# A change to a kernel

A Trainium2 kernel in raw Bass. Each change is traced through the code before it is run; then its result is given, and at the end why.

## The inputs

From the reference program:

~~~python
kernel_name = 'mk_macaron_d1_jaxref_r4_9c28f5'
_drawn_inputs = setup_inputs
def setup_inputs(seed: int=0):
    np.random.seed(seed)
    _w = jnp.asarray
    def _L0_attn_setup():
        import jax, jax.numpy as jnp
        import numpy as np
        E = 256
        HID = 256
        H = 16
        D = HID // H
        ROPE_BASE = 10000.0
        def _rope(t):
            S = t.shape[2]
            inv_freq = 1.0 / ROPE_BASE ** (jnp.arange(0, D, 2, dtype=jnp.float32) / D)
            ang = jnp.arange(S, dtype=jnp.float32)[:, None] * inv_freq[None, :]
            cos, sin = (jnp.cos(ang), jnp.sin(ang))
            t1, t2 = (t[..., 0::2], t[..., 1::2])
            r1 = t1 * cos - t2 * sin
            r2 = t1 * sin + t2 * cos
            return jnp.stack([r1, r2], axis=-1).reshape(t.shape).astype(t.dtype)
        key = jax.random.key(seed)
        ks = jax.random.split(key, 7)
        sc_in = 1.0 / np.sqrt(E)
        sc_hid = 1.0 / np.sqrt(HID)
        return {'x': jax.random.normal(ks[0], (2, 512, E), dtype=jnp.float32), 'Wq': jax.random.normal(ks[1], (HID, E), dtype=jnp.float32) * sc_in, 'Wk': jax.random.normal(ks[2], (HID, E), dtype=jnp.float32) * sc_in, 'Wv': jax.random.normal(ks[3], (HID, E), dtype=jnp.float32) * sc_in, 'bv': jax.random.normal(ks[4], (HID,), dtype=jnp.float32) * sc_in, 'Wo': jax.random.normal(ks[5], (E, HID), dtype=jnp.float32) * sc_hid, 'bo': jax.random.normal(ks[6], (E,), dtype=jnp.float32) * sc_hid}
    _L0_attn_in = _L0_attn_setup()
    def _L0_ffn_setup():
        import jax, jax.numpy as jnp
        import numpy as np
        import math
        BETA = 0.9
        THRESHOLD = 1.0
        NUM_STEPS = 5
        ALPHA = 2.0
        @jax.custom_vjp
        def spike_fn(u):
            return (u > 0).astype(u.dtype)
        def _spike_fwd(u):
            return (spike_fn(u), u)
        def _spike_bwd(u, g):
            s = jnp.pi / 2.0 * ALPHA * u
            return (g * (ALPHA / 2.0) / (1.0 + s * s),)
        spike_fn.defvjp(_spike_fwd, _spike_bwd)
        key = jax.random.key(seed)
        k1, k2, k3 = jax.random.split(key, 3)
        n_embd = 256
        x = jax.random.normal(k1, (4, 512, n_embd), dtype=jnp.float32)
        W_fc = jax.random.normal(k2, (4 * n_embd, n_embd), dtype=jnp.float32) / math.sqrt(n_embd)
        W_proj = jax.random.normal(k3, (n_embd, 4 * n_embd), dtype=jnp.float32) / math.sqrt(4 * n_embd)
        return {'x': x, 'W_fc': W_fc, 'W_proj': W_proj}
    _L0_ffn_in = _L0_ffn_setup()
    _d = {'L0_attn_x': _L0_attn_in['x'], 'L0_attn_Wq': _L0_attn_in['Wq'], 'L0_attn_Wk': _L0_attn_in['Wk'], 'L0_attn_Wv': _L0_attn_in['Wv'], 'L0_attn_bv': _L0_attn_in['bv'], 'L0_attn_Wo': _L0_attn_in['Wo'], 'L0_attn_bo': _L0_attn_in['bo'], 'L0_ffn_W_fc': _L0_ffn_in['W_fc'], 'L0_ffn_W_proj': _L0_ffn_in['W_proj']}
    _x0 = _d['L0_attn_x']
    _d['L0_attn_x'] = jax.random.normal(jax.random.fold_in(jax.random.key(seed), 1), (2, 2048, 256), dtype=_x0.dtype)
    del _x0
    return _d
def setup_inputs(seed=0):
    import zlib
    import numpy as np
    out = dict(_drawn_inputs(seed))
    spreads = {}
    factors = {}
    for name, (base, spread) in spreads.items():
        noise = np.random.default_rng([zlib.crc32(name.encode()), seed]).standard_normal(out[name].shape)
        drawn = base * np.exp(spread * noise) if base else spread * noise
        out[name] = jnp.asarray(drawn.astype(out[name].dtype))
    for name, factor in factors.items():
        out[name] = (out[name] * factor).astype(out[name].dtype)
    return out
~~~

## The kernel

This version passes the check below. Parts that the changes do not touch are left out, as marked.

~~~python
import concourse.bass as bass
from concourse import mybir
from contextlib import ExitStack
F32 = mybir.dt.float32
F32R = mybir.dt.float32r
BF16 = mybir.dt.bfloat16
ALU = mybir.AluOpType
ACT = mybir.ActivationFunctionType
AX = mybir.AxisListType
P = 128
E = 256
EC = E // P
F = 1024
FC = F // P
B = 2
S = 2048
TOK = B * S
CH = 512
T = CH // P
NC = TOK // CH
# ... lines 21 to 29 left out
LAG = 3
# ... lines 31 to 35 left out
def ffn_phase(nc, first, src, dst, w, io, shared):
    tag = "a" if first else "c"
    with ExitStack() as ctx:
# ... lines 39 to 42 left out
        def sem(name):
            return ctx.enter_context(nc.semaphore(f"{name}_{tag}"))
# ... lines 45 to 47 left out
        ident, identb = sb("ident", [P, P]), sb("identb", [P, P], BF16)
        bias = sb("bias", [P, E])
        xin = sb("xin", [P, T, E])
        xn = sb("xn", [P, T, E])
        xT_hi, xT_lo = sb("xT_hi", [P, EC, CH], F32R), sb("xT_lo", [P, EC, CH], F32R)
        mT_hi, mT_lo = sb("mT_hi", [P, EC, CH], F32R), sb("mT_lo", [P, EC, CH], F32R)
        stats, mv, ln = sb("stats", [P, T, 6]), sb("mv", [P, T, 2]), sb("ln", [P, 6, T])
        relu, hsq = sb("relu", [P, 2, CH]), sb("hsq", [P, 2, CH])
        h_hi, h_lo = sb("h_hi", [P, HB, CH], F32R), sb("h_lo", [P, HB, CH], F32R)
        y = sb("y", [P, EC, CH])
        mem, part = sb("mem", [P, 2, EC, CH]), sb("part", [P, EC, CH])
        count = sb("count", [P, EC, CH], BF16)
        xres = sb("xres", [P, T, E])
        xsum = sb("xsum", [P, T, E])
        if first:
            xm = sb("xm", [P, T, E])
            mstats, mmv, mln = sb("mstats", [P, T, 6]), sb("mmv", [P, T, 2]), sb("mln", [P, 6, T])
# ... lines 65 to 67 left out
            qkT = sb("qkT", [P, 12, CH], BF16)
# ... lines 69 to 72 left out
            split = list(zip(("up", "down", "qkv"), staged, (up_hi, down_hi, proj_hi), (up_lo, down_lo, proj_lo)))
        else:
            ain = sb("ain", [P, T, E])
            xb, x2 = sb("xb", [P, T, E]), sb("x2", [P, T, E])
            split = [("o", sb("stage_o", [P, EC * E])[:, :], proj_hi, proj_lo)]
        tps, yps = pb("tps", [P, EC, CH]), pb("yps", [P, EC, CH])
        ups, gps = pb("ups", [P, 2, CH]), pb("gps", [P, 2, CH])
        gpsb = [gps[:, g, :].bitcast(BF16) for g in range(2)]
        counts = tps[:, 0, :].bitcast(BF16)
        norm_steps = ("stats", "aggr", "var", "std", "rec", "sq", "err", "fix", "rstd", "norm", "T", "hi", "evac")
        names = ["w_in_" + n for n, _, _, _ in split]
        names += ["const_in", "w_hi", "w_lo", "identb_ok", "x_in", "res_in", "up_done", "relu_done", "hi_done",
                  "sq_done", "lo_done", "down_done", "y_evac", "spike", "count_T", "sum_done", "sum_out"]
        names += ["pre_" + n for n in norm_steps]
        if first:
            names += ["mid_" + n for n in norm_steps]
            names += ["qk_done", "qk_evac", "v_done", "v_evac", "v_out", "rope_mul", "rope_done",
                      "p0_done", "p1_done", "rest_done", "p2_done", "fill_done", "fill_evac", "qkT_out0", "qkT_out1"]
# ... lines 91 to 101 stand in the diff
            return ap[bass.ds(c * CH, CH), :].rearrange("(t p) e -> p t e", p=P)
        def wait(eng, name, value):
            if not isinstance(value, int) or value > 0:
                eng.wait_ge(s[name], value)
# ... lines 106 to 112 stand in the diff
                body(it, lambda k: True)
            for n in range(hi, end):
                body(n, lambda k: 0 <= n - k < NC)
        block = ctx.enter_context(nc.Block())
        @block.sync
        def _(sp):
            def load_weight(i):
                name, st, _, _ = split[i]
                sp.dma_start(st.rearrange("p (c n) -> p c n", n=w[name].shape[1]),
                             w[name].rearrange("(c p) n -> p c n", p=P)).then_inc(s["w_in_" + name], 16)
            if first:
                sp.dma_start(xin[:, :, :], rows(src, 0)).then_inc(s["x_in"], 16)
                load_weight(0)
            else:
                sp.dma_start(ain[:, :, :], rows(io["attn"], 0)).then_inc(s["a_in"], 16)
                load_weight(0)
                sp.dma_start(xin[:, :, :], rows(src, 0)).then_inc(s["x_in"], 16)
            sp.dma_start(ident[:, :], w["ident"]).then_inc(s["const_in"], 16)
            sp.dma_start(bias[:, :], w["bv" if first else "bo"].partition_broadcast(P)).then_inc(s["const_in"], 16)
            if first:
                for tab, name in ((cosb, "cos"), (sinb, "sin")):
                    sp.dma_start(tab[:, :, :, :], w[name].rearrange("(t p) (k i) -> p t k i", p=P, k=2))\
                      .then_inc(s["const_in"], 16)
                load_weight(1)
                load_weight(2)
            def hold(name, value):
                if not isinstance(value, int) or value > 0:
# ... lines 140 to 160 stand in the diff
                        hold("x2_out", 16 * (it - 1))
                    sp.dma_start(xres[:, :, :], rows(src if first else io["x2"], it - 2)).then_inc(s["res_in"], 16)
# ... lines 163 to 178 stand in the diff
            wait(sp, "sum_out", 16 * NC)
            if first:
                wait(sp, "v_out", 16 * NC)
                wait(sp, "qkT_out0", 48 * NC)
                wait(sp, "qkT_out1", 48 * NC)
            else:
                wait(sp, "x2_out", 16 * NC)
        @block.scalar
        def _(act):
# ... lines 188 to 196 stand in the diff
                if i in (0, T):
                    wait(act, f"qkT_out{i // T}", 48 * c)
# ... lines 199 to 204 stand in the diff
                    wait(act, "fill_done", FILLS * (c - 1) + 2 * t + 2)
                    act.activation(parts[:, t, 0, :], rq[:, t, :], ACT.Copy).then_inc(s["p0_done"], 1)
                else:
                    wait(act, "rest_done", T * c + t + 1)
                    act.activation(parts[:, t, 1, :], rest[:, t, :], ACT.Copy).then_inc(s["p1_done"], 1)
            def body(it, has):
                for f in range(FC):
                    if f == LAG and has(1):
# ... lines 213 to 221 stand in the diff
                        wait(act, "sq_done", n - 1)
                        act.activation(relu[:, f % 2, :], ups[:, f % 2, :], ACT.Relu).then_inc(s["relu_done"], 1)
                    if has(-1) and f == 7:
                        wait(act, "up_done", FC * it + FC)
                        high("pre", it + 1, xT_hi)
                    if has(0):
# ... lines 228 to 240 stand in the diff
                            if f % 2 == 1 and has(k):
                                part(it - k, i // 2, which)
                        k, i = turn_of("qkv", f)
                        if f % 2 == 0 and has(k):
                            c, t = it - k, i // 2
                            wait(act, "qk_done", T * c + t + 1)
                            wait(act, "rope_done", 2 * (T * (c - 1) + t + 1))
                            act.activation(qk[:, t, :], gps[:, 0, :], ACT.Copy).then_inc(s["qk_evac"], 1)
# ... lines 249 to 254 stand in the diff
                if name in ("up", "o"):
# ... lines 256 to 263 stand in the diff
        def _(dve):
            def norm_stats(which, c, x, st, m, l):
                for t in range(T):
                    dve.bn_stats(st[:, t, :], x[:, t, :]).then_inc(s[which + "_stats"], 1)
                wait(dve, which + "_stats", T * c + T)
                dve.sem_inc(passed_dve, 1)
                for t in range(T):
                    dve.bn_aggr(m[:, t, :], st[:, t, :]).then_inc(s[which + "_aggr"], 1)
                wait(dve, which + "_aggr", T * c + T)
                dve.tensor_scalar(l[:, 0, :], m[:, :, 1], EPS, None, ALU.add).then_inc(s[which + "_var"], 1)
            def norm(which, c, x, o, m, l):
                wait(dve, which + "_std", c + 1)
                dve.reciprocal(l[:, 2, :], l[:, 1, :]).then_inc(s[which + "_rec"], 1)
                wait(dve, which + "_rec", c + 1)
                dve.tensor_tensor(l[:, 3, :], l[:, 2, :], l[:, 2, :], ALU.mult).then_inc(s[which + "_sq"], 1)
                wait(dve, which + "_sq", c + 1)
                dve.tensor_tensor(l[:, 4, :], l[:, 3, :], l[:, 0, :], ALU.mult).then_inc(s[which + "_err"], 1)
                wait(dve, which + "_err", c + 1)
                dve.tensor_scalar(l[:, 5, :], l[:, 4, :], -0.5, 1.5, ALU.mult, ALU.add).then_inc(s[which + "_fix"], 1)
                wait(dve, which + "_fix", c + 1)
                dve.tensor_tensor(l[:, 3, :], l[:, 2, :], l[:, 5, :], ALU.mult).then_inc(s[which + "_rstd"], 1)
                wait(dve, which + "_rstd", c + 1)
                wait(dve, which + "_T", c)
                for t in range(T):
# ... lines 288 to 296 stand in the diff
                    step, what = (k - 1) // 3, (k - 1) % 3
                    cur, sign, above = (y, 1.0, ALU.is_gt) if step == 0 else (mem[:, (step - 1) % 2], -1.0, ALU.is_lt)
                    cur = cur[:, :, :] if step == 0 else cur
                    if k == 0:
                        wait(dve, "y_evac", c + 1)
# ... lines 302 to 309 left out
                    elif what == 1:
                        dve.scalar_tensor_tensor(out=mem[:, step % 2], in0=cur, scalar=sign * THRESHOLD,
                                                 in1=part[:, :, :], op0=above, op1=ALU.subtract)\
# ... lines 313 to 317 left out
            def sum_(c):
                wait(dve, "count_T", c + 1)
                wait(dve, "res_in", 16 * (c + 1))
                wait(dve, "sum_out", 16 * c)
                dve.scalar_tensor_tensor(out=xsum[:, :, :].rearrange("p t e -> p (t e)"), in0=counts,
                                         scalar=0.5 / STEPS, in1=xres[:, :, :].rearrange("p t e -> p (t e)"),
                                         op0=ALU.mult, op1=ALU.add).then_inc(s["sum_done"], 1)
            def attn_sum(c):
                wait(dve, "o_done", c + 1)
                wait(dve, "xb_done", c + 1)
                wait(dve, "x2_out", 16 * c)
                dve.tensor_tensor(x2[:, :, :].rearrange("p t e -> p (t e)"), gps[:, :, :].rearrange("p g n -> p (g n)"),
                                  xb[:, :, :].rearrange("p t e -> p (t e)"), ALU.add).then_inc(s["x2_done"], 1)
# ... lines 331 to 338 stand in the diff
                    if f != LAG and has(k):
                        before = sum(SPIKES[x % FC] for x in range(LAG, f + FC * (f < LAG)))
                        spikes(it - k, before, before + SPIKES[f])
                    if has(0):
                        n = it * FC + f
                        wait(dve, "sq_done", n + 1)
                        wait(dve, "hi_done", n + 1)
# ... lines 346 to 371 stand in the diff
                            c, t = it - q, i // 2
                            wait(dve, "p1_done", T * c + t + 1)
                            dve.tensor_tensor(parts[:, t, 2, :], rest[:, t, :], parts[:, t, 1, :], ALU.subtract)\
                               .then_inc(s["p2_done"], 1)
                        q, i = turn_of("v", f)
                        if has(q):
                            c, t = it - q, i // 2
                            wait(dve, "v_done", T * c + t + 1)
                            wait(dve, "v_out", 16 * c)
                            dve.tensor_tensor(v[:, t, :], gps[:, 0, 0:E], bias[:, :], ALU.add).then_inc(s["v_evac"], 1)
            def split_low(i):
                _, st, hi, lo = split[i]
                dve.wait_ge(s["w_hi"], i + 1)
                dve.tensor_tensor(lo[:, :, :].rearrange("p c n -> p (c n)"), st,
                                  hi[:, :, :].rearrange("p c n -> p (c n)").bitcast(F32), ALU.subtract)\
                   .then_inc(s["w_lo"], 1)
            if first:
                wait(dve, "x_in", 16)
                norm_stats("pre", 0, xin, stats, mv, ln)
                split_low(0)
# ... lines 392 to 401 stand in the diff
                split_low(2)
                wait(dve, "const_in", CONSTS)
            pipeline(dve, body)
        @block.gpsimd
        def _(pool):
            def rope(c, t, half):
                n = 2 * (T * c + t) + half
                if half == 0:
# ... lines 410 to 412 left out
                def table(tab):
                    return tab[:, bass.ds(T * c + t, 1), :, :].rearrange("p o k i -> p (o k) i").unsqueeze(2)\
                        .broadcast_to([P, 2, H, D // 2])
                wait(pool, "rope_done", n - 1)
                pool.sem_inc(passed, 1)
                for m, tab in enumerate((sinb, cosb) if half else (cosb, sinb)):
                    pool.tensor_tensor(prod[:, 2 * half + m, :].rearrange("p (k h i) -> p k h i", k=2, h=H),
# ... lines 420 to 423 left out
                pool.tensor_tensor(o[:, :, :, half], p4[:, 2 * half], p4[:, 2 * half + 1],
                                   ALU.add if half else ALU.subtract).then_inc(s["rope_done"], 1)
            def add_bias(c):
                wait(pool, "x_in", 16 * (c + 1))
                wait(pool, "x2_done", c)
                pool.tensor_tensor(xb[:, :, :], xin[:, :, :], bias[:, :].unsqueeze(1).broadcast_to([P, T, E]), ALU.add)\
                    .then_inc(s["xb_done"], 1)
            def body(it, has):
                for f in range(FC):
                    if has(0):
                        n = it * FC + f
# ... lines 435 to 438 left out
                    if first:
                        k, i = turn_of("rope", f)
                        if has(k):
                            rope(it - k, i // 2, i % 2)
                        k, i = turn_of("rest", f)
                        if f % 2 == 0 and has(k):
                            c, t = it - k, i // 2
                            wait(pool, "p0_done", T * c + t + 1)
# ... lines 447 to 459 stand in the diff
            def up(it, f):
                n = it * FC + f
                if f == 0:
                    wait(pe, "pre_evac", it + 1)
                wait(pe, "relu_done", n - 1)
                for i, (wt, x, c) in enumerate([(a, b, c) for c in range(EC) for a, b in
                                                ((up_hi, xT_hi), (up_hi, xT_lo), (up_lo, xT_hi))]):
                    last = pe.matmul(ups[:, f % 2, :], wt[:, c, f * P:(f + 1) * P], x[:, c, :],
                                     start=(i == 0), stop=(i == 3 * EC - 1))
                last.then_inc(s["up_done"], 1)
            def down(it, f):
                if f == 0:
                    wait(pe, "y_evac", it)
                    if first and isinstance(it, int) and it == 0:
                        wait(pe, "w_lo", 2)
                wait(pe, "lo_done", it * FC + f + 1)
                for c in range(EC):
                    for i, (wt, h) in enumerate(((down_hi, h_hi), (down_hi, h_lo), (down_lo, h_hi))):
# ... lines 478 to 487 stand in the diff
                for t in range(T):
                    for k in range(EC):
                        last = pe.transpose(counts[:, t * E + k * P:t * E + (k + 1) * P],
                                            count[:, k, t * P:(t + 1) * P], identb[:, :])
                last.then_inc(s["count_T"], 1)
            def fill(c, i):
                t, half = divmod(i, 2)
                if half == 0:
                    wait(pe, "p2_done", T * c + t + 1)
                wait(pe, "fill_evac", FILLS * c + i)
                for b in range(FB):
                    a, blk = divmod(FB * half + b, 4)
                    last = pe.transpose(gpsb[1][:, b * P:(b + 1) * P], parts[:, t, a, blk * P:(blk + 1) * P],
                                        identb[:, :])
                last.then_inc(s["fill_done"], 1)
            def project(out, t, c0, c1):
                for i, (wt, x, c) in enumerate([(a, b, c) for c in range(EC) for a, b in
                                                ((proj_hi, mT_hi), (proj_hi, mT_lo), (proj_lo, mT_hi))]):
                    last = pe.matmul(out, x[:, c, t * P:(t + 1) * P], wt[:, c, c0:c1],
                                     start=(i == 0), stop=(i == 3 * EC - 1))
                return last
            def qkv(c, i):
                t = i // 2
                if i == 0:
                    wait(pe, "mid_evac", c + 1)
                if i % 2 == 0:
                    wait(pe, "v_evac", T * c + t)
                    project(gps[:, 0, :], t, 0, 2 * E).then_inc(s["qk_done"], 1)
                else:
                    wait(pe, "qk_evac", T * c + t + 1)
# ... lines 518 to 525 stand in the diff
                    last = project(gps[:, t // 2, (t % 2) * E:(t % 2 + 1) * E], t, 0, E)
                last.then_inc(s["o_done"], 1)
            def body(it, has):
                for f in range(FC):
                    if f > 0 and has(0):
                        up(it, f)
# ... lines 532 to 554 stand in the diff
                    if f == 6 and has(-1):
# ... lines 556 to 574 stand in the diff
                wait(pe, "w_lo", 1)
            pipeline(pe, body)
def attention_phase(nc, w, io):
    with ExitStack() as ctx:
        def sb(name, shape, dt=F32):
            return ctx.enter_context(nc.sbuf_tensor(name, shape, dt))
        def pb(name, shape, dt=F32):
            return ctx.enter_context(nc.psum_tensor(name, shape, dt))
        def sem(name):
            return ctx.enter_context(nc.semaphore(name))
        KB = S // P
        NJ = S // CH
# ... lines 587 to 589 left out
        qT = [sb(f"qT{p}", [P, NJ, G, CH], BF16) for p in range(2)]
# ... lines 591 to 593 left out
        probs = sb("probs", [P, PBUF, G, CH])
        ident, identb = sb("ident_b", [P, P]), sb("identb_b", [P, P], BF16)
# ... lines 596 to 600 left out
        osum = sb("osum", [P, CH])
        denom = sb("denom", [P, T * G])
        att = sb("att", [P, T, G * D])
        s_ps = [pb(f"s_ps{p}", [P, 2, CH]) for p in range(2)]
        m_ps = pb("m_ps", [P, 2, CH])
        o_ps = pb("o_ps", [P, CH])
        t_ps = pb("t_ps", [P, CH])
        const_in, const_ok, ones_ok = sem("const_in_b"), sem("const_ok_b"), sem("ones_ok")
        qk_in = [sem(f"qk_in{p}") for p in range(2)]
        vs_in = [sem(f"vs_in{p}") for p in range(2)]
        v_ready, s_done, exp_done, diag_done, pv_done = (sem(n) for n in (
            "v_ready", "s_done", "exp_done", "diag_done", "pv_done"))
        max_done, max_read, neg_done, neg_step, neg_turned, neg_out, shift_in = (sem(n) for n in (
            "max_done", "max_read", "neg_done", "neg_step", "neg_turned", "neg_out", "shift_in"))
        neg_zero = sem("neg_zero")
        passed = sem("passed_b")
        o_read, o_turned, denom_done, att_done, att_out = (sem(n) for n in (
# ... lines 618 to 625 left out
        UNITS = [(j, t, h, k, CH if k < j else P * (t + 1))
                 for j in range(NJ) for t in range(T) for h in range(G) for k in range(j + 1)]
        MAX_FROM, MAX_TO = -20, 20
        def place_units():
# ... lines 630 to 634 left out
            slots, done, full, u = {}, 0, 0, 0
            for s, r in zip(range(MAX_FROM, MAX_TO), room):
                full += r * sum(cost) / sum(room)
                slots[s] = []
                while u < len(UNITS) and (done + cost[u] / 2 <= full):
                    slots[s].append(u)
                    done += cost[u]
# ... lines 642 to 673 left out
        def wait(eng, sem, value):
            if not isinstance(value, int) or value > 0:
                eng.wait_ge(sem, value)
        def preceding(dn, j):
            return (dn, j - 1) if j else (dn - 1, NJ - 1)
        def exists(i, dn):
            return not isinstance(i, int) or 2 * i + dn < B * NG
        def steps(eng, body):
            turn = [(dn, j) for dn in range(2) for j in range(NJ)][2:] + [(2, 0), (2, 1)]
            body(0, 0, 0, False)
            body(0, 0, 1, False)
            with eng.Fori(0, PAIRS - 1) as i:
                for dn, j in turn:
                    body(i, dn, j, False)
            for dn, j in turn[:-2]:
# ... lines 689 to 694 left out
        def _(sp):
            sp.dma_start(ident[:, :], w["ident"]).then_inc(const_in, 16)
            sp.dma_start(mask[:, :], w["mask"]).then_inc(const_in, 16)
            def load(i, dn, terms):
                tok, row = place(i, dn)
                p = dn % 2
                for m in terms:
                    q, k = (io["qkT"][a, bass.ds(row + first, G * D), bass.ds(tok, S)] for a, first in
                            ((QS[m], 0), (KS[m], E)))
                    for j in range(NJ):
                        sp.dma_start(qT[p][D * m:D * (m + 1), j, :, :],
                                     q[:, j * CH:(j + 1) * CH].rearrange("(h d) t -> d h t", d=D))\
                          .then_inc(qk_in[p], 16)
                    sp.dma_start(kT[p][D * m:D * (m + 1), :, :], k.rearrange("(h d) t -> d h t", d=D))\
                      .then_inc(qk_in[p], 16)
                    if m == 0:
                        sp.dma_start(v_in[p][:, :, :], io["v"][bass.ds(tok, S), bass.ds(row, G * D)]
                                     .rearrange("(k p) n -> p k n", p=P)).then_inc(vs_in[p], 16)
            def shift(i, dn, j):
                n = 2 * i + dn
                sp.wait_ge(neg_out, step_no(n, j) + 1)
                for a in range(3):
                    sp.dma_start(qT[dn % 2][KR + a:KR + a + 1, j, :, :],
                                 shiftT[a * G * T:(a + 1) * G * T, :]).then_inc(shift_in, 16)
            def body(i, dn, j, final):
                n = 2 * i + dn
                if j < 3 and exists(i, dn + 1):
                    if j == 0 and (dn > 0):
                        sp.wait_ge(s_done, exp_units(n, 0, 0))
                        sp.wait_ge(v_ready, n)
# ... lines 725 to 733 left out
            def store(i, dn, j):
                tok, row = place(i, dn)
                sp.wait_ge(att_done, step_no(2 * i + dn, j) + 1)
                sp.dma_start(io["attn"][bass.ds(tok + j * CH, CH), bass.ds(row, G * D)]
# ... lines 738 to 742 left out
            steps(sp, body)
            sp.wait_ge(att_out, 16 * NJ * B * NG)
        @block.gpsimd
        def _(pool):
# ... lines 747 to 753 left out
            def body(i, dn, j, final):
                n = 2 * i + dn
                for a in range(T):
                    pool.wait_ge(exp_done, FREE_S + exp_units(n, j, T * j + a + 1))
                    tile = probs[:, (T * j + a) % PBUF, :, P * a:P * (a + 1)]
                    pool.sem_inc(passed, 1)
# ... lines 760 to 763 left out
        def _(act):
            act.sem_inc(exp_done, FREE_S)
            act.wait_ge(const_in, 32)
            act.activation(identb[:, :], ident[:, :], ACT.Copy).then_inc(const_ok, 1)
            act.activation(maskb[:, :], mask[:, :], ACT.Copy).then_inc(const_ok, 1)
            def widen(i, dn):
                act.wait_ge(vs_in[dn % 2], 16 * (i + dn // 2 + 1))
                act.activation(v_w[dn % 2][:, :, :, 0:D].rearrange("p k h d -> p (k h) d"),
                               v_in[dn % 2][:, :, :].rearrange("p k (h d) -> p (k h) d", d=D), ACT.Copy)\
                    .then_inc(v_ready, 1)
            def read_sum(i, dn, j):
# ... lines 775 to 777 left out
                act.activation(osum[:, :], o_ps[:, :], ACT.Copy).then_inc(o_read, 1)
            def body(i, dn, j, final):
                n = 2 * i + dn
                for b in range(T * j + T):
                    off = max(0, b - T * j) * P
                    act.wait_ge(pv_done, key_blocks(n, j, b) + 1)
                    for hp in range(2):
                        act.wait_ge(s_done, exp_units(n, j, b) + hp + 1)
                        act.activation(probs[:, b % PBUF, 2 * hp:2 * hp + 2, off:CH], s_ps[hp][:, :, off:CH], ACT.Exp)\
# ... lines 787 to 797 left out
        def _(dve):
            dve.sem_inc(max_read, FREE_M)
# ... lines 800 to 807 left out
            def negate(i, dn, j, k):
# ... lines 809 to 814 left out
                elif k == 1:
# ... lines 816 to 818 left out
                elif k == 2:
                    dve.wait_ge(neg_step, 4 * t + 2)
                    dve.tensor_tensor(negrest[:, :], negmax[:, :], negparts[:, 0, :], ALU.subtract).then_inc(neg_step, 1)
                elif k == 3:
                    dve.wait_ge(neg_step, 4 * t + 3)
                    dve.tensor_copy(negparts[:, 1, :], negrest[:, :]).then_inc(neg_step, 1)
                else:
                    dve.wait_ge(neg_step, 4 * t + 4)
                    dve.tensor_tensor(negparts[:, 2, :], negrest[:, :], negparts[:, 1, :], ALU.subtract)\
# ... lines 828 to 866 left out
        def _(pe):
            pe.sem_inc(pv_done, FREE_P)
            def find(i, dn, u):
# ... lines 870 to 875 left out
                mm = pe.matmul(m_ps[:, u % 2, 0:width], q, kT[dn % 2][0:KR, h, k * CH:k * CH + width],
# ... lines 877 to 887 left out
            def turn_sum(i, dn, j, final=False):
# ... lines 889 to 896 left out
                for t in range(T):
                    mm = pe.transpose(t_ps[:, t * P:(t + 1) * P], osum[:, t * P:(t + 1) * P], ident[:, :])
                mm.then_inc(o_turned, 1)
            def scores(i, dn, j, b, hp):
# ... lines 901 to 905 left out
                for h in range(2):
                    mm = pe.matmul(s_ps[hp][:, h, off:CH], kT[dn % 2][0:KC, 2 * hp + h, b * P:(b + 1) * P],
                                   qT[dn % 2][0:KC, j, 2 * hp + h, off:CH], start=True, stop=True)
                mm.then_inc(s_done, 1)
            def products(i, dn, j, b, half):
                n = 2 * i + dn
                off = max(0, b - T * j) * P
                if half == 0 and b == 0:
# ... lines 914 to 916 left out
                if half == 0 and b < T * j:
                    pe.wait_ge(exp_done, FREE_S + exp_units(n, j, b + 1))
                elif half == 0:
                    pe.wait_ge(diag_done, T * step_no(n, j) + b - T * j + 1)
                cut = CH if b == 0 else max(off, CH // 2)
                start, end = (off, cut) if half == 0 else (cut, CH)
                if start < end:
                    for h in range(G):
                        mm = pe.matmul(o_ps[VW * h:VW * (h + 1), start:end], v_w[dn % 2][:, b, h, :],
                                       probs[:, b % PBUF, h, start:end], start=(b == 0), stop=(b == T * j + T - 1))
                    if end == CH:
                        mm.then_inc(pv_done, 1)
            def body(i, dn, j, final):
                last = T * j + T
                for b in range(last):
# ... lines 932 to 945 left out
                    for half in range(2):
                        if b >= 2:
                            products(i, dn, j, b - 2, half)
                        elif (dn, j) != (0, 0):
                            pdn, pj = preceding(dn, j)
                            products(i, pdn, pj, T * pj + T - 2 + b, half)
                        if half == 0:
# ... lines 953 to 955 left out
                if final:
                    for b in (last - 2, last - 1):
                        for half in range(2):
                            products(i, dn, j, b, half)
# ... lines 960 to 968 left out
def build(nc, x, w, out):
    x1 = nc.dram_tensor("x1", (TOK, E), F32, kind="Internal").ap()
    v = nc.dram_tensor("v_tok", (TOK, E), F32, kind="Internal").ap()
    qkT = nc.dram_tensor("qkT_parts", (3, 2 * E, TOK), BF16, kind="Internal").ap()
    attn = nc.dram_tensor("attn_tok", (TOK, E), F32, kind="Internal").ap()
    x2 = nc.dram_tensor("x2_tok", (TOK, E), F32, kind="Internal").ap()
    with ExitStack() as ctx:
        shared = [ctx.enter_context(nc.sbuf_tensor(name, shape, F32R)) for name, shape in
                  (("up_hi", [P, EC, F]), ("up_lo", [P, EC, F]), ("down_hi", [P, FC, E]), ("down_lo", [P, FC, E]))]
        ffn_phase(nc, True, x, x1, w, {"v": v, "qkT": qkT}, shared)
        attention_phase(nc, w, {"v": v, "qkT": qkT, "attn": attn})
        ffn_phase(nc, False, x1, out, w, {"attn": attn, "x2": x2}, shared)
def kernel(L0_attn_x, L0_attn_Wq, L0_attn_Wk, L0_attn_Wv, L0_attn_bv, L0_attn_Wo, L0_attn_bo, L0_ffn_W_fc,
# ... lines 982 to 991 left out
    arrays = {
# ... lines 993 to 995 left out
        "qkv": np.concatenate([np.asarray(L0_attn_Wq).T, np.asarray(L0_attn_Wk).T, np.asarray(L0_attn_Wv).T], axis=1),
# ... lines 997 to 1011 left out
~~~

## The check

Each version is built for the chip and then run in the instruction-level simulator with its race detector on. The run must end, and the outputs must be finite and agree with the reference within bounds. A version can fail by a data race, a semaphore race, a deadlock, NaN or inf, wrong values, a read of memory that it has not written, or a refusal by the build. The simulator fills memory that was never written with NaN and refuses most reads of bytes that still belong to an earlier tile.

## Change 1, to the kernel above

~~~diff
--- before.py
+++ after.py
@@ -91,11 +91,11 @@
         else:
             names += ["a_in", "a_T", "a_hi", "a_evac", "o_done", "xb_done", "x2_done", "x2_out"]
         s = {n: sem(n) for n in names}
-        passed, passed_dve, passed_sp = sem("passed"), sem("passed_dve"), sem("passed_sp")
+        passed, passed_dve, passed_sp, passed_act = (sem("passed" + x) for x in ("", "_dve", "_sp", "_act"))
         CONSTS = 16 * (4 if first else 2)
         SP = 3 * (STEPS - 1) + 1
         FROM = {"qkv": 2, "rope": 3, "v": 3, "p0": 5, "rest": 6, "p1": 7, "fill": 8}
-        SPIKES = dict(zip([(LAG + x) % FC for x in range(FC)], (2, 1, 1, 1, 2, 1, 3, 2) if first else (1, 1, 1, 2, 2, 2, 2, 2)))
+        SPIKES = dict(zip([(LAG + x) % FC for x in range(FC)], (1, 1, 1, 3, 2, 2, 1, 2) if first else (1, 2, 2, 1, 2, 2, 2, 1)))
         FILLS = 2 * T
         FB = 12 // 2
         def rows(ap, c):
@@ -106,7 +106,7 @@
         def turn_of(what, f):
             return (3 if f >= FROM[what] else 4), (f - FROM[what]) % FC
         def pipeline(eng, body):
-            lo, hi, end = (5, NC - 1, NC + 5) if first else (3, NC - 1, NC + 3)
+            lo, hi, end = (5, NC - 1, NC + 5) if first else (3, NC - 2, NC + 3)
             for n in range(lo):
                 body(n, lambda k: 0 <= n - k < NC)
             with eng.Fori(lo, hi) as it:
@@ -140,21 +140,28 @@
                     sp.wait_ge(s[name], value)
                     if not isinstance(value, int):
                         sp.sem_inc(passed_sp, 1)
+            def hold(name, value):
+                if not isinstance(value, int) or value > 0:
+                    sp.wait_ge(s[name], value)
+                    if not isinstance(value, int):
+                        sp.sem_inc(passed_sp, 1)
             def store_parts(c, half):
                 hold("fill_evac", FILLS * c + T * (half + 1))
                 n = CH // 2
                 for a in range(3):
                     sp.dma_start(io["qkT"][a].rearrange("(k p) n -> p k n", p=P)[:, :, bass.ds(c * CH + half * n, n)],
                                  qkT[:, 4 * a:4 * a + 4, half * n:(half + 1) * n]).then_inc(s[f"qkT_out{half}"], 16)
+            def load_chunk(c):
+                if first:
+                    hold("pre_norm", c)
+                else:
+                    hold("a_T", c)
+                    sp.dma_start(ain[:, :, :], rows(io["attn"], c)).then_inc(s["a_in"], 16)
+                    hold("xb_done", c)
+                sp.dma_start(xin[:, :, :], rows(src, c)).then_inc(s["x_in"], 16)
             def body(it, has):
-                if has(-1):
-                    if first:
-                        hold("pre_norm", it + 1)
-                    else:
-                        hold("a_T", it + 1)
-                        sp.dma_start(ain[:, :, :], rows(io["attn"], it + 1)).then_inc(s["a_in"], 16)
-                        hold("xb_done", it + 1)
-                    sp.dma_start(xin[:, :, :], rows(src, it + 1)).then_inc(s["x_in"], 16)
+                if has(-1 if first else -2):
+                    load_chunk(it + (1 if first else 2))
                 if has(2):
                     hold("sum_done", it - 2)
                     if not first:
@@ -163,16 +170,14 @@
                 if first and has(4):
                     hold("v_evac", T * (it - 3))
                     sp.dma_start(rows(io["v"], it - 4), v[:, :, :]).then_inc(s["v_out"], 16)
-                    store_parts(it - 4, 0)
+                if not first and has(-1):
+                    hold("x2_done", it + 2)
+                    sp.dma_start(rows(io["x2"], it + 1), x2[:, :, :]).then_inc(s["x2_out"], 16)
                 if has(2):
                     hold("sum_done", it - 1)
                     sp.dma_start(rows(dst, it - 2), xsum[:, :, :]).then_inc(s["sum_out"], 16)
-                if not first and has(-1):
-                    hold("x2_done", it + 2)
-                    sp.dma_start(rows(io["x2"], it + 1), x2[:, :, :]).then_inc(s["x2_out"], 16)
-                if first and has(4):
-                    store_parts(it - 4, 1)
             if not first:
+                load_chunk(1)
                 wait(sp, "x2_done", 1)
                 sp.dma_start(rows(io["x2"], 0), x2[:, :, :]).then_inc(s["x2_out"], 16)
             pipeline(sp, body)
@@ -188,9 +193,9 @@
             def std(which, c, l):
                 wait(act, which + "_var", c + 1)
                 act.activation(l[:, 1, :], l[:, 0, :], ACT.Sqrt).then_inc(s[which + "_std"], 1)
-            def high(which, c, hi):
+            def high(which, c, hi, bank=tps):
                 wait(act, which + "_T", c + 1)
-                act.activation(hi[:, :, :], tps[:, :, :], ACT.Copy).then_inc(s[which + "_hi"], 1)
+                act.activation(hi[:, :, :], bank[:, :, :], ACT.Copy).then_inc(s[which + "_hi"], 1)
             def fill_evac(c, i):
                 t, half = divmod(i, 2)
                 wait(act, "fill_done", FILLS * c + i + 1)
@@ -199,6 +204,13 @@
                 act.activation(qkT[:, FB * half:FB * (half + 1), t * P:(t + 1) * P],
                                gpsb[1][:, 0:FB * P].rearrange("p (k n) -> p k n", k=FB), ACT.Copy)\
                     .then_inc(s["fill_evac"], 1)
+            def store_parts(c, half):
+                wait(act, "fill_evac", FILLS * c + T * (half + 1))
+                act.sem_inc(passed_act, 1)
+                n = CH // 2
+                for a in range(3):
+                    act.dma_start(io["qkT"][a].rearrange("(k p) n -> p k n", p=P)[:, :, bass.ds(c * CH + half * n, n)],
+                                  qkT[:, 4 * a:4 * a + 4, half * n:(half + 1) * n]).then_inc(s[f"qkT_out{half}"], 16)
             def part(c, t, k):
                 if k == 0:
                     wait(act, "rope_done", 2 * (T * c + t + 1))
@@ -213,9 +225,6 @@
                         wait(act, "down_done", FC * it)
                         wait(act, "spike", SP * (it - 1))
                         act.activation(y[:, :, :], yps[:, :, :], ACT.Copy).then_inc(s["y_evac"], 1)
-                    if first and f == 2 and has(3):
-                        wait(act, "v_done", T * (it - 3))
-                        high("mid", it - 3, mT_hi)
                     n = it * FC + f
                     if has(0):
                         wait(act, "up_done", n + 1)
@@ -228,13 +237,13 @@
                         wait(act, "relu_done", n + 1)
                         wait(act, "down_done", n - HB + 1)
                         act.activation(h_hi[:, f % HB, :], relu[:, f % 2, :], ACT.Square).then_inc(s["hi_done"], 1)
-                    if not first and has(-1) and f == 1:
-                        wait(act, "o_done", it + 1)
-                        high("a", it + 1, mT_hi)
-                    if first and has(2) and f == 7:
+                    if first and has(2) and f == 5:
                         std("mid", it - 2, mln)
-                    if has(-1) and f == 5:
+                    if has(-1) and f == (2 if first else 3):
                         std("pre", it + 1, ln)
+                    if not first and has(-2) and f == 5:
+                        wait(act, "o_done", it + 2)
+                        high("a", it + 2, mT_hi, gps)
                     if first:
                         for which, what in enumerate(("p0", "p1")):
                             k, i = turn_of(what, f)
@@ -249,6 +258,11 @@
                         k, i = turn_of("fill", f)
                         if has(k):
                             fill_evac(it - k, i)
+                            if i % T == T - 1:
+                                store_parts(it - k, i // T)
+                        if f == 0 and has(3):
+                            wait(act, "v_done", T * (it - 3))
+                            high("mid", it - 3, mT_hi)
             for name, st, hi, _ in split:
                 act.wait_ge(s["w_in_" + name], 16)
                 act.activation(hi[:, :, :].rearrange("p c n -> p (c n)"), st, ACT.Copy).then_inc(s["w_hi"], 1)
@@ -256,8 +270,12 @@
                     act.wait_ge(s["const_in"], CONSTS)
                     act.activation(identb[:, :], ident[:, :], ACT.Copy).then_inc(s["identb_ok"], 1)
                     if not first:
-                        high("a", 0, mT_hi)
-                    std("pre", 0, ln)
+                        high("a", 0, mT_hi, gps)
+                        std("pre", 0, ln)
+                        act.wait_ge(s["o_done"], 1)
+                        high("a", 1, mT_hi, gps)
+                    else:
+                        std("pre", 0, ln)
                     high("pre", 0, xT_hi)
             pipeline(act, body)
         @block.vector
@@ -288,9 +306,9 @@
                     last = dve.tensor_scalar(o[:, t, :], x[:, t, :], m[:, t, 0:1], l[:, 3, t:t + 1],
                                              ALU.subtract, ALU.mult)
                 last.then_inc(s[which + "_norm"], 1)
-            def low(which, c, hi, lo):
+            def low(which, c, hi, lo, bank=tps):
                 wait(dve, which + "_hi", c + 1)
-                dve.tensor_tensor(lo[:, :, :], tps[:, :, :], hi[:, :, :].bitcast(F32), ALU.subtract)\
+                dve.tensor_tensor(lo[:, :, :], bank[:, :, :], hi[:, :, :].bitcast(F32), ALU.subtract)\
                    .then_inc(s[which + "_evac"], 1)
             def spikes(c, k0, k1):
                 for k in range(k0, k1):
@@ -331,8 +349,10 @@
                 wait(dve, "x2_done", c + 1)
             def body(it, has):
                 for f in range(FC):
-                    if first and f == 2 and has(3):
+                    if first and f == 1 and has(3):
                         low("mid", it - 3, mT_hi, mT_lo)
+                    if not first and f == 1 and has(-1):
+                        attn_sum(it + 1)
                     if f == 7 and has(-1):
                         low("pre", it + 1, xT_hi, xT_lo)
                     k = 1 if f >= LAG else 2
@@ -346,26 +366,23 @@
                         wait(dve, "down_done", n - HB + 1)
                         dve.tensor_tensor(h_lo[:, f % HB, :], hsq[:, f % 2, :], h_hi[:, f % HB, :].bitcast(F32),
                                           ALU.subtract).then_inc(s["lo_done"], 1)
-                    if not first and f == 1 and has(-1):
-                        low("a", it + 1, mT_hi, mT_lo)
+                    if not first and f == 6 and has(-2):
+                        low("a", it + 2, mT_hi, mT_lo, gps)
                     if f == LAG and has(k):
                         spikes(it - k, 0, SPIKES[f])
-                    if f == 3:
-                        if has(2):
-                            sum_(it - 2)
-                        if not first and has(-1):
-                            attn_sum(it + 1)
-                    if f == 4 and has(-1):
+                    if f == 3 and has(2):
+                        sum_(it - 2)
+                    if f == (0 if first else 2) and has(-1):
                         if first:
                             wait(dve, "x_in", 16 * (it + 2))
                         norm_stats("pre", it + 1, xin if first else x2, stats, mv, ln)
-                    if f == 5 and has(-1):
+                    if f == (3 if first else 4) and has(-1):
                         norm("pre", it + 1, xin if first else x2, xn, mv, ln)
-                    if first and f == 6 and has(2):
+                    if first and f == 4 and has(2):
                         wait(dve, "sum_done", it - 1)
                         norm_stats("mid", it - 2, xsum, mstats, mmv, mln)
-                    if first and f == 0 and has(3):
-                        norm("mid", it - 3, xsum, xm, mmv, mln)
+                    if first and f == 6 and has(2):
+                        norm("mid", it - 2, xsum, xm, mmv, mln)
                     if first and f % 2 == 1:
                         q, i = turn_of("p1", f)
                         if has(q):
@@ -392,10 +409,11 @@
                 norm("pre", 0, xin, xn, mv, ln)
             else:
                 split_low(0)
-                low("a", 0, mT_hi, mT_lo)
+                low("a", 0, mT_hi, mT_lo, gps)
                 attn_sum(0)
                 norm_stats("pre", 0, x2, stats, mv, ln)
                 norm("pre", 0, x2, xn, mv, ln)
+                low("a", 1, mT_hi, mT_lo, gps)
             low("pre", 0, xT_hi, xT_lo)
             if first:
                 split_low(1)
@@ -447,13 +465,14 @@
                             wait(pool, "p2_done", T * (c - 1) + t + 1)
                             pool.tensor_tensor(rest[:, t, :], rq[:, t, :], parts[:, t, 0, :], ALU.subtract)\
                                 .then_inc(s["rest_done"], 1)
-                    if not first and has(-1) and f == 2:
-                        add_bias(it + 1)
+                    if not first and has(-2) and f == 4:
+                        add_bias(it + 2)
             wait(pool, "const_in", CONSTS)
             if first:
                 wait(pool, "w_lo", 3)
             else:
                 add_bias(0)
+                add_bias(1)
             pipeline(pool, body)
         @block.tensor
         def _(pe):
@@ -478,10 +497,10 @@
                         last = pe.matmul(yps[:, c, :], wt[:, f, c * P:(c + 1) * P], h[:, f % HB, :],
                                          start=(f == 0 and i == 0), stop=(f == FC - 1 and i == 2))
                 last.then_inc(s["down_done"], 1)
-            def turn(x, done):
+            def turn(x, done, bank=tps):
                 for t in range(T):
                     for c in range(EC):
-                        last = pe.transpose(tps[:, c, t * P:(t + 1) * P], x[:, t, c * P:(c + 1) * P], ident[:, :])
+                        last = pe.transpose(bank[:, c, t * P:(t + 1) * P], x[:, t, c * P:(c + 1) * P], ident[:, :])
                 last.then_inc(s[done], 1)
             def count_turn(c):
                 wait(pe, "spike", SP * (c + 1))
@@ -518,8 +537,8 @@
                     project(gps[:, 0, 0:E], t, 2 * E, 3 * E).then_inc(s["v_done"], 1)
             def attn_turn(c):
                 wait(pe, "a_in", 16 * (c + 1))
-                wait(pe, "pre_evac", c)
-                turn(ain, "a_T")
+                wait(pe, "x2_done", c)
+                turn(ain, "a_T", gps)
             def attn_out(c):
                 wait(pe, "a_evac", c + 1)
                 for t in range(T):
@@ -532,43 +551,40 @@
                     if f == 3 and has(2):
                         if first and has(3):
                             wait(pe, "mid_evac", it - 2)
-                        if not first and has(-1):
-                            wait(pe, "a_evac", it + 2)
                         count_turn(it - 2)
-                    if not first and f == 2 and has(-1):
+                    if not first and f == 1 and has(-1):
                         attn_out(it + 1)
                     k = 0 if f >= LAG else 1
                     if has(k):
                         down(it - k, (f - LAG) % FC)
                     if first:
                         k, i = turn_of("qkv", f)
-                        if has(k):
+                        if has(k) and i < FC - 1:
                             qkv(it - k, i)
-                        if f == 1 and has(3):
-                            wait(pe, "mid_norm", it - 2)
-                            if has(0):
-                                wait(pe, "pre_evac", it + 1)
-                            turn(xm, "mid_T")
                         k, i = turn_of("fill", f)
                         if has(k):
                             fill(it - k, i)
+                        if f == 0 and has(4):
+                            qkv(it - 4, FC - 1)
                     if f == 6 and has(-1):
                         wait(pe, "pre_norm", it + 2)
                         if has(2):
                             wait(pe, "sum_done", it - 1)
-                        elif not first:
-                            wait(pe, "a_evac", it + 2)
                         turn(xn, "pre_T")
                     if f == 0 and has(0):
                         up(it, 0)
-                    if not first and f == 0 and has(-1):
-                        attn_turn(it + 1)
+                    if first and f == 0 and has(3):
+                        wait(pe, "mid_norm", it - 2)
+                        turn(xm, "mid_T")
+                    if not first and f == 5 and has(-2):
+                        attn_turn(it + 2)
             wait(pe, "const_in", CONSTS)
             wait(pe, "identb_ok", 1)
             if not first:
                 attn_turn(0)
                 wait(pe, "w_lo", 1)
                 attn_out(0)
+                attn_turn(1)
             wait(pe, "pre_norm", 1)
             turn(xn, "pre_T")
             if first:
~~~

### Trace

1. Hunks in order.
- Adds semaphore `passed_act` and redistributes `SPIKES`.
- `pipeline`: the second phase's `hi` drops to NC-2.
- sp: `hold` is printed twice; `load_chunk` is factored out and runs two chunks ahead in the second phase; `store_parts` leaves sp; the x2 store now precedes the xsum store.
- act: `high` takes a bank; `store_parts` now issues DMAs from the scalar queue; "mid" `high` moves from f==2 to the end of f==0; "mid" `std` goes from f 7 to 5; "pre" `std` from 5 to 2 (first) or 3; "a" `high` works on chunk it+2 at f==5 in `gps`.
- dve: `low` takes a bank; mid `low` is at f 1; `attn_sum` at f 1; a `low` at f 6; pre stats and norm are earlier; mid stats at f 4 and mid norm at f 6.
- pool: `add_bias(it+2)` at f 4, with two in the prologue.
- pe: `turn` takes a bank; `attn_turn` uses `gps` and waits on x2_done; qkv i==7 moves from f==1 to f==0; the mid turn moves to the end of f==0; several tps waits are dropped.

2. Counts. SP = 3*4+1 = 13. First tuple: 1+1+1+3+2+2+1+2 = 13. Second: 1+2+2+1+2+2+2+1 = 13. Both match.

3. Loop bounds. NC = 4096/512 = 8. The second phase runs 3 static trips, then Fori 3..5, then 6..10. `has(-2)` touches it+2 ≤ 7 inside the Fori, and static trip 6 filters chunk 8 out. The first phase has Fori 5..6, where it+1 ≤ 7. Bounds agree.

4. `store_parts` on act. `if i % T == T - 1` fires at i=3 and i=7. It waits for `fill_evac` 8c+4 and 8c+8, just produced. i=0..3 fills t=0,1, the columns 0:256 of half 0. The refill waits `qkT_out{i // T}` at 48*c, three DMAs of 16 each. The source is SBUF, the target DRAM, and the scalar queue may issue DMAs. Closed by those waits.

5. Does the mid turn, without its old `pre_evac` wait, overwrite tps too early? At f==0, `up(it, 0)` stands just before it on PE and executes `wait(pe, "pre_evac", it + 1)` whenever `has(0)`. For it ≥ 8 no newer pre turn exists, and the mid_norm wait follows sum_done for the same chunk. The bank is free.

6. Does mid norm at f==6 wait on something later? For c = it-2 it needs `mid_std` c+1, issued by act at f==5, and `mid_T` ≥ it-2, given by PE at f==0 of the same trip. xsum is written at f==3 of the next trip, behind count_T. PE issues that after `wait(pe, "mid_evac", it - 2)`, itself after mid_norm. No loop here.

7. qkv turns. `turn_of("qkv", f)` with FROM 2 gives f=2..7 -> k=3, i=0..5; f=0 -> k=4, i=6; f=1 -> k=4, i=7. PE excludes i==7 from the ordinary place and calls `qkv(it - 4, FC - 1)` at f==0. PE's order at f==0 is now: down, `qkv(it-4, 6)`, fill, `qkv(it-4, 7)`, then `up(it, 0)`, then `turn(xm, "mid_T")`. At f==0 the top-of-body up is skipped by `if f > 0 and has(0)`.

8. What does `qkv(c, 7)` need? t = 3, the odd branch: `wait(pe, "qk_evac", T * c + t + 1)`, that is 4c+4. Act increments qk_evac only at even f: f=2 (t=0), f=4 (t=1), f=6 (t=2), and f=0 of the next trip (t=3). So the value 4c+4 comes from act's f==0 of trip it = c+4.

9. What does act pass before it at f==0? In body order: `n = it * FC + f`, `if has(0): wait(act, "up_done", n + 1)`, the Relu, then the Square behind relu_done and down_done, and only then `act.activation(qk[:, t, :], gps[:, 0, :], ACT.Copy)` with the qk_evac increment. The up_done wait therefore precedes the evacuation.

10. Earlier trips. it = 0..3: `has(4)` is false, so the new qkv call is absent. At it=3, f=0 PE does up(3,0), then the mid turn of chunk 0; act waits up_done 25, works, then evacuates mid at the end of f==0. At f=2,4,6 of it=3, `qkv(0,0)`, `(0,2)`, `(0,4)` get evacuated as act passes. up_done reaches 32 and qk_evac reaches 3.

11. Trip it=4, f=0. PE: `qkv(0,6)` raises qk_done to 4; fill(0,0) needs p2_done 1, produced by dve at it=3, f=7 through `turn_of("p1", 7)`, so it can pass. Then `qkv(0,7)` waits for qk_evac ≥ 4, which stands at 3. Act: waits up_done ≥ 4*8+0+1 = 33; it stands at 32. The 33rd increment is in `up(4, 0)`, behind `qkv(0,7)` in PE's stream. PE waits on act and act waits on PE.

12. Can another engine break this cycle? `up_done` is incremented only in `up`, and `qk_evac` only by act's copy. `has(0)` is true at it=4 since 0 ≤ 4 < 8, so neither the wait nor the late up is filtered. TensorE's reordering pulls only LDWEIGHTS ahead, and the sequencer stops at the wait. Before the change i==7 sat at f==1, after up(it,0), so act could evacuate at f==0. The cycle is closed.

13. Remaining places. Second phase: `attn_turn(it+2)` overwrites `gps` after `wait(pe, "x2_done", c)` with c = it+2, meaning attn_sum(it+1), the last reader. `high("a", it+2)` waits o_done it+2, so attn_out(it+1) has finished with mT_hi. `low` runs at f 6, and attn_out of the next trip waits a_evac. `add_bias(c)` waits x2_done c before overwriting xb. The prologue pairs two turns, highs and lows, with `x2_done` ≥ 1 between them. The doubled `hold` definition is identical.

14. Weighing. Nothing earlier than it=4 in the first phase is seen to fail. The cycle in step 11 depends on no timing: it follows from program order on PE and ScalarE. Forecast: the kernel stops in the first FFN phase at trip 4, with PE on qk_evac ≥ 4 and ScalarE on up_done ≥ 33.

Verdict before the run: it deadlocks (chance of passing: 3 in 100).

### Result

The version deadlocked.

~~~text
DeadlockException: Deadlock detected!
simulate(): machine quiescent with 17 timeline(s) still parked — deadlock:
  Core 0: ACT waits for PE, PE waits for ACT.
  The program has branches, so an instruction said to be still to come may never run.
  Core 0: ACT is stuck at I-405 (EventSemaphore, just before kernel.py:232): up_done_a (Sem109) is 32 and must be >= 33. PE I-3651 (Matmult, kernel.py:486) would add 1, but comes 12 instructions after I-3638, where PE is stuck; 23 more instructions would add to it.
  Core 0: PE is stuck at I-3638 (Matmult, kernel.py:525): qk_evac_a (Sem147) is 3 and must be >= 4. ACT I-411 (Activation, kernel.py:257) would add 1, but comes 4 instructions after I-405, where ACT is stuck; 24 more instructions would add to it.
  Core 0: DVE is stuck at I-1564 (EventSemaphore, just before kernel.py:367): sq_done_a (Sem112) is 32 and must be >= 33. PL I-2377 (TensorTen
~~~

## Trying a fix

Step 11 found it: PE parks in `qkv(0, 7)` with `qk_evac_a` at 3, needing 4, while ACT holds `up_done_a` at 32, needing 33. The call must follow `up(it, 0)` yet precede `turn(xm, "mid_T")`, keeping the evacuation of mid at f==0.

~~~diff
--- before.py
+++ after.py
@@ -565,6 +565,4 @@
                         if has(k):
                             fill(it - k, i)
-                        if f == 0 and has(4):
-                            qkv(it - 4, FC - 1)
                     if f == 6 and has(-1):
                         wait(pe, "pre_norm", it + 2)
@@ -574,4 +572,6 @@
                     if f == 0 and has(0):
                         up(it, 0)
+                    if first and f == 0 and has(4):
+                        qkv(it - 4, FC - 1)
                     if first and f == 0 and has(3):
                         wait(pe, "mid_norm", it - 2)
~~~

At it=4, `up(4, 0)` raises up_done to 33 before PE waits, so ACT copies `qkv(0, 6)` out and raises qk_evac to 4. The v product then frees ACT's `v_done` wait ahead of "mid" `high`, and DVE evacuates at f==1. `up` uses `ups`, not `gps`, so the swap adds no bank conflict. The risk left is a race hidden later, in the stores from the scalar queue or the second phase's `gps` turns; their printed waits appear to close. Chance of passing: 87 in 100.

The patched version passed the check.

The pass confirms the forecast: with `up(it, 0)` ahead of `qkv(it - 4, FC - 1)`, the first phase runs through trip 4 and the stores and `gps` turns show no race in the simulator; the patched version was not run on a chip. The patch cures the fault. It gives up only the v product's place before `up(it, 0)`; the call stays at f==0, ahead of the mid turn. The two hunks are one move and were tested together. The try said that the call must also precede `turn(xm, "mid_T")`; the deadlock asks only that it follow `up(it, 0)`. The turn waits for `mid_norm`, which does not depend on this v product, and "mid" `high` waits for both `v_done` and `mid_T`, so the place ahead of the turn is a choice.

## Why change 1 failed

The rule comes from the code and the message: an instruction behind an unmet wait on its own queue cannot supply the increment that frees it. Before the change the call for i==7 stood at f==1, behind `up(it, 0)`, and that order protected it. A chip would hang too. The Trainium skill's page on debugging hangs names an unsatisfiable set of semaphore waits as a usual cause, and its TensorE page allows only LDWEIGHTS to be pulled ahead.

The trace in hindsight. Step 11 decided the case and holds. Steps 7 to 9 supply the order, and step 12 rules out another source of either increment.

The patched version keeps everything else in the change. Its pass agrees, for the simulator only, with what steps 4, 5, 6 and 13 concluded about the scalar-queue stores, the dropped tps waits, the earlier mid norm, and the move of the attention turns to `gps`. The trace named no second fault, and the run showed none.

To carry over. When a call with a wait moves earlier within a pipelined loop body, find the increment it waits for, list what the producing engine waits for before that increment, and check that none of it comes from instructions now behind the moved call. Where a third engine supplies one of those waits, follow that engine's earlier waits in the same way. Start with the first trip in which the call's `has(k)` guard is true.
